# A change to a kernel

A Trainium2 kernel in Tile for eight cores. Each change is traced through the code before it is run; then its result is given, and at the end why.

## The inputs

From the reference program:

~~~python
kernel_name = 'mk_xattn_ffn_d1_seqx_r8_ecbbb5'
~~~

The reference program's inputs, by name, type and shape, before any split over the cores:

~~~text
x: bfloat16 [64, 128, 128]
ctx_768: bfloat16 [64, 77, 96]
L0_xattn_Wq: bfloat16 [128, 1024]
L0_xattn_Wk: bfloat16 [96, 1024]
L0_xattn_Wv: bfloat16 [96, 1024]
L0_xattn_Wo: bfloat16 [1024, 128]
L0_xattn_bo: bfloat16 [128]
L0_ffn_w_gate: bfloat16 [512, 128]
L0_ffn_w_up: bfloat16 [512, 128]
L0_ffn_w_down: bfloat16 [128, 512]
~~~

## The kernel

This version passes the check below.

~~~python
import concourse.bass as bass
import concourse.replica_groups as rg
from concourse import mybir
from concourse.masks import make_identity
BF = mybir.dt.bfloat16
F16 = mybir.dt.float16
F32 = mybir.dt.float32
I32 = mybir.dt.int32
ALU = mybir.AluOpType
ACTF = mybir.ActivationFunctionType
AX = mybir.AxisListType
ET = mybir.EngineType
ALL = ("core_a", "core_b", "hbm")
G = 4
NK = 77
LIMIT = 1e25
RND = 1536.0
def input_shard_spec():
    return {"x": (ALL, None, None), "ctx_768": (ALL, None, None)}
def peer(arm, logical):
    node = arm.node_id_4
    dst = rg.logical_to_physical_core_id(logical % 128, node)
    a = rg.CoreAddress.from_physical(dst)
    return a.pnc, a.rid, rg.get_dma_mask_from_physical(arm.pa.phys, dst)
def arrivals(arm):
    base, node = arm.logical - arm.logical % 8, arm.node_id_4
    me = rg.logical_to_physical_core_id(base % 128, node)
    return sum(
        rg.get_dma_mask_from_physical(rg.logical_to_physical_core_id((base + r) % 128, node), me).bit_count()
        for r in range(1, 8)
    )
def kernel(tc, ins, outs):
    nc = tc.nc
    out = outs[0]
    V, A, P, T, S = nc.vector, nc.scalar, nc.gpsimd, nc.tensor, nc.sync
    from contextlib import ExitStack
    with ExitStack() as es:
        cst = es.enter_context(tc.sbuf_pool(name="cst", bufs=1))
        wk = es.enter_context(tc.sbuf_pool(name="wk", bufs=3))
        ps = es.enter_context(tc.psum_pool(name="ps", bufs=2))
        recv = [cst.tile([128, 7, 256], BF, name=f"recv{g}") for g in range(G)]
        x_sb = cst.tile([128, G, 2, 128], BF, name="x_sb")
        ctx_sb = cst.tile([128, 5, 96], BF, name="ctx_sb")
        wq_sb = cst.tile([128, 1024], BF, name="wq_sb")
        wk_sb = cst.tile([128, 1024], BF, name="wk_sb")
        wv_sb = cst.tile([128, 1024], BF, name="wv_sb")
        wo_sb = cst.tile([128, 8, 128], BF, name="wo_sb")
        bo_sb = cst.tile([128, 128], BF, name="bo_sb")
        wf_sb = cst.tile([128, 3, 512], BF, name="wf_sb")
        x_v = ins["x"].rearrange("(g b) t d -> g (b t) d", g=G).rearrange("g (p j) d -> p g j d", j=2)
        c_v = ins["ctx_768"].rearrange("b k c -> (b k) c")
        S.dma_start(out=x_sb[:, 0:1], in_=x_v[:, 0:1])
        A.dma_start(out=ctx_sb[:, 0:4], in_=c_v[0:512].rearrange("(c p) d -> p c d", p=128))
        A.dma_start(out=ctx_sb[0:104, 4], in_=c_v[512:616])
        S.dma_start(out=wk_sb[0:96], in_=ins["L0_xattn_Wk"][:, :])
        S.dma_start(out=x_sb[:, 1:G], in_=x_v[:, 1:G])
        S.dma_start(out=wq_sb[:], in_=ins["L0_xattn_Wq"][:, :])
        A.dma_start(out=wv_sb[0:96], in_=ins["L0_xattn_Wv"][:, :])
        S.dma_start(out=wo_sb[:], in_=ins["L0_xattn_Wo"].rearrange("(c p) o -> p c o", p=128))
        S.dma_start(out=bo_sb[:], in_=ins["L0_xattn_bo"].rearrange("(o d) -> o d", o=1).to_broadcast([128, 128]))
        S.dma_start(out=wf_sb[:, 0], in_=ins["L0_ffn_w_gate"].rearrange("(p c) d -> p (c d)", c=4))
        S.dma_start(out=wf_sb[:, 1], in_=ins["L0_ffn_w_up"].rearrange("(p c) d -> p (c d)", c=4))
        S.dma_start(out=wf_sb[:, 2], in_=ins["L0_ffn_w_down"][:, :])
        idb = cst.tile([128, 128], BF, name="idb")
        make_identity(nc, idb[:])
        idh = cst.tile([128, 128], F16, name="idh")
        one0 = cst.tile([128, 128], BF, name="one0")
        V.memset(one0[:], 1.0)
        onef = cst.tile([128, 128], F32, name="onef")
        P.memset(onef[:], 1.0)
        mhalf = cst.tile([128, G, 2], F32, name="mhalf")
        V.memset(mhalf[:], -0.5)
        wake = cst.tile([128, 1], F32, name="wake")
        A.activation(wake[:], one0[:, 0:1], ACTF.Exp)
        xnT = cst.tile([128, G, 256], BF, name="xnT")
        ctxT = cst.tile([128, 616], BF, name="ctxT")
        V.memset(wk_sb[96:128], 0.0)
        V.memset(wv_sb[96:128], 0.0)
        V.memset(ctxT[96:128], 0.0)
        QT = cst.tile([128, G, 8, 256], BF, name="QT")
        KT = cst.tile([128, G, 8, 154], BF, name="KT")
        VV = cst.tile([128, 8, 16, 66], BF, name="VV")
        V.memset(VV[64:128, 0:2], 0.0)
        ptb = [cst.tile([128, 2, 4, 128], BF, name=f"ptb{i}") for i in range(3)]
        V.memset(ptb[0][64:128], 0.0)
        P.memset(ptb[1][64:128], 0.0)
        P.memset(VV[0:NK, 0:2, :, 64:65], 1.0)
        P.tensor_copy(idh[:], idb[:])
        den = cst.tile([128, 8, 2, 2, 4], F32, name="den")
        x1 = cst.tile([128, G, 2, 128], F32, name="x1")
        wgu = cst.tile([128, 2, 512], BF, name="wgu")
        wd = cst.tile([128, 4, 128], BF, name="wd")
        xo = cst.tile([128, G, 256], BF, name="xo")
        ot = cst.tile([128, G, 8, 2, 2, 64], BF, name="ot")
        mv1 = cst.tile([128, G, 2, 2], F32, name="mv1")
        rs1 = cst.tile([128, G, 2], F32, name="rs1")
        nb1 = cst.tile([128, G, 2], F32, name="nb1")
        def evac(eng, dst, src):
            if eng is A:
                A.copy(dst, src)
            else:
                V.tensor_copy(dst, src)
        def stats(dst, src, nm):
            st = wk.tile([128, 2, 6], F32, name=f"st_{nm}", tag="st")
            for j in range(2):
                V.bn_stats(st[:, j], src[:, j])
            for j in range(2):
                V.bn_aggr(dst[:, j], st[:, j])
        st1 = cst.tile([128, G, 2, 6], F32, name="st1")
        def ln1_stats(g):
            for j in range(2):
                V.bn_stats(st1[:, g, j], x_sb[:, g, j])
            for j in range(2):
                V.bn_aggr(mv1[:, g, j], st1[:, g, j])
        def ln1_rstd(gs):
            V.tensor_scalar(rs1[:, gs], mv1[:, gs, :, 1], 1e-5, None, ALU.add)
            P.tensor_tensor(rs1[:, gs], rs1[:, gs], mhalf[:, gs], ALU.pow)
        def ln1_shift(gs):
            V.scalar_tensor_tensor(nb1[:, gs], mv1[:, gs, :, 0], -1.0, rs1[:, gs], ALU.mult, ALU.mult)
        xns = {}
        def ln1_apply(g, eng):
            xn = wk.tile([128, 2, 128], BF, name=f"xn{g}", tag="xn")
            for j in range(2):
                eng.tensor_scalar(xn[:, j], x_sb[:, g, j], rs1[:, g, j:j + 1], nb1[:, g, j:j + 1], ALU.mult, ALU.add)
            xns[g] = xn
        def ln1_t(g):
            xn = xns.pop(g)
            pt = ps.tile([128, 2, 128], BF, name=f"xt{g}", tag="sm", bufs=3)
            for j in range(2):
                T.transpose(pt[:, j], xn[:, j], idb[:])
            V.tensor_copy(xnT[:, g], pt[:].rearrange("p j t -> p (j t)"))
        def ctx_t():
            pt = ps.tile([96, 616], BF, name="ctxT_ps", tag="sm", bufs=3)
            for c in range(5):
                n = 128 if c < 4 else 104
                T.transpose(pt[:, c * 128:c * 128 + n], ctx_sb[0:n, c], idb[0:n, 0:n])
            A.copy(ctxT[0:96], pt[:])
        def qt(g, c, eng):
            pq = ps.tile([128, 2, 256], F32, name=f"q{g}{c}", tag="sm", bufs=3)
            for i in range(2):
                T.matmul(pq[:, i], wq_sb[:, bass.ts(2 * c + i, 128)], xnT[:, g], start=True, stop=True)
            evac(eng, QT[:, g, 2 * c:2 * c + 2], pq[:])
        def kt(g, c, eng):
            n = 3 if c < 2 else 2
            pk = ps.tile([128, 3, 154], F32, name=f"k{g}{c}", tag="sm", bufs=3)
            for i in range(n):
                T.matmul(pk[:, i], wk_sb[:, bass.ts(3 * c + i, 128)], ctxT[:, g * 154:(g + 1) * 154], start=True, stop=True)
            evac(eng, KT[:, g, 3 * c:3 * c + n], pk[:, 0:n])
        def vv(b, i, eng):
            pv = ps.tile([NK, 512], F32, name=f"v{b}{i}", tag="sm", bufs=3)
            T.matmul(pv[:], ctxT[:, b * NK:(b + 1) * NK], wv_sb[:, bass.ts(i, 512)], start=True, stop=True)
            evac(eng, VV[0:NK, b, 8 * i:8 * i + 8, 0:64], pv[:].rearrange("k (h d) -> k h d", d=64))
        pts, ons, pTs = {}, {}, {}
        sps, oks = {}, {}
        def scores(n):
            b, c = divmod(n, 2)
            g, hb = divmod(b, 2)
            sp = [ps.tile([NK, 4, 128], F32, name=f"s{n}{s}", tag="s", bufs=3) for s in range(2)]
            for i in range(4):
                for s in range(2):
                    pr = 4 * c + i
                    rows = slice(64 * s, 64 * s + 64)
                    T.matmul(
                        sp[s][:, i].rearrange("k (j p) -> k j p", j=2),
                        KT[rows, g, pr, hb * NK:(hb + 1) * NK],
                        QT[rows, g, pr].rearrange("d (j h p) -> d j h p", j=2, h=2)[:, :, hb],
                        start=True, stop=True,
                    )
            sps[n] = sp
        def expo(n, s):
            A.activation(ptb[n % 3][0:NK, s], sps[n][s][:], ACTF.Exp, scale=0.125)
        def heads_mm(n, s):
            b, c = divmod(n, 2)
            pt = ptb[n % 3]
            o = ps.tile([128, 4, 65], F32, name=f"o{n}{s}", tag="o", bufs=2)
            for i in range(4):
                T.matmul(o[:, i], pt[:, s, i], VV[:, b, 2 * (4 * c + i) + s, 0:65], start=True, stop=True)
            V.reciprocal(den[:, b, c, s], o[:, :, 64])
            oks[n, s] = o
        def heads_norm(n, s):
            b, c = divmod(n, 2)
            o = oks.pop((n, s))
            if c == 0 and s == 0:
                ons[b] = wk.tile([128, 2, 4, 2, 64], BF, name=f"on{b}", tag="on")
            V.tensor_tensor(
                ons[b][:, c, :, s], o[:, :, 0:64],
                den[:, b, c, s].unsqueeze(2).to_broadcast([128, 4, 64]), ALU.mult,
            )
            if c == 1 and s == 1:
                g, hb = divmod(b, 2)
                ob = ons.pop(b)
                for j in range(2):
                    S.dma_start_transpose(
                        out=ot[:, g, :, j, hb],
                        in_=ob[64 * j:64 * j + 64].rearrange("p c i s d -> p (c i s d)"),
                    )
        xb = cst.tile([128, G, 2, 128], F32, name="xb")
        def bias(g):
            for j in range(2):
                P.tensor_tensor(xb[:, g, j], x_sb[:, g, j], bo_sb[:], ALU.add)
        ys = {}
        def wo_mm(g, j):
            if j == 0:
                ys[g] = ps.tile([128, 2, 128], F32, name=f"y{g}", tag="sm", bufs=3)
            for pr in range(8):
                T.matmul(ys[g][:, j], ot[:, g, pr, j].rearrange("p h t -> p (h t)"), wo_sb[:, pr], start=pr == 0, stop=pr == 7)
        def wo_add(g):
            V.tensor_tensor(x1[:, g], ys.pop(g)[:], xb[:, g], ALU.add)
        asum = cst.tile([128, 3], F32, name="asum")
        wm = cst.tile([128, 3], F32, name="wm")
        wr = cst.tile([128, 3], F32, name="wr")
        t1s = []
        def ternary_sum(w):
            V.tensor_reduce(asum[:, w:w + 1], wf_sb[:, w], AX.X, ALU.add, apply_absolute_value=True)
        def ternary_mean():
            msum = ps.tile([128, 3], F32, name="msum", tag="sm", bufs=3)
            T.matmul(msum[:], onef[:], asum[:], start=True, stop=True)
            V.tensor_scalar(wm[:], msum[:], 1.0 / 65536, 1e-5, ALU.mult, ALU.max)
        def ternary_mean2():
            V.reciprocal(wr[:], wm[:])
            for w in range(3):
                t1 = wk.tile([128, 512], F16, name=f"t1{w}", tag="t1")
                P.tensor_scalar(t1[:], wf_sb[:, w], wr[:, w:w + 1], RND, ALU.mult, ALU.add)
                t1s.append(t1)
        def ternary_clip(w):
            V.tensor_scalar(t1s[w][:], t1s[w][:], RND + 1.0, RND - 1.0, ALU.min, ALU.max)
        def ternary_b(w):
            t1 = t1s[w]
            pw = ps.tile([128, 4, 128], F16, name=f"pw{w}", tag="sm", bufs=3)
            for c in range(4):
                src = t1[:, bass.ts(c, 128)] if w < 2 else t1[:].rearrange("o (p c) -> o c p", c=4)[:, c]
                T.transpose(pw[:, c], src, idh[:])
            dst = wgu[:, w] if w < 2 else wd[:].rearrange("p c o -> p (c o)")
            V.tensor_scalar(dst, pw[:].rearrange("p c o -> p (c o)"), -RND, None, ALU.add)
        hqs, dhs = {}, {}
        mv2 = cst.tile([128, G, 2, 2], F32, name="mv2")
        st2 = cst.tile([128, G, 2, 6], F32, name="st2")
        rs2 = cst.tile([128, G, 2], F32, name="rs2")
        c2 = cst.tile([128, G, 2, 128], F32, name="c2")
        am2 = cst.tile([128, G, 2], F32, name="am2")
        ri2 = cst.tile([128, G, 2], F32, name="ri2")
        f2 = cst.tile([128, G, 2], F32, name="f2")
        dq2 = cst.tile([128, G, 3, 2], F32, name="dq2")
        q2 = cst.tile([128, 8, 128], F16, name="q2")
        qT2 = cst.tile([128, 8, 128], BF, name="qT2")
        def ln2(g):
            def stat():
                for j in range(2):
                    V.bn_stats(st2[:, g, j], x1[:, g, j])
            def aggr():
                for j in range(2):
                    V.bn_aggr(mv2[:, g, j], st2[:, g, j])
            def eps():
                V.tensor_scalar(rs2[:, g], mv2[:, g, :, 1], 1e-5, None, ALU.add)
                for j in range(2):
                    P.tensor_scalar(c2[:, g, j], x1[:, g, j], -1.0, mv2[:, g, j, 0:1], ALU.mult, ALU.add)
                P.tensor_tensor(rs2[:, g], rs2[:, g], mhalf[:, g], ALU.pow)
            def amax():
                V.tensor_reduce(am2[:, g], c2[:, g], AX.X, ALU.max, apply_absolute_value=True)
            def scale():
                V.tensor_tensor(am2[:, g], am2[:, g], rs2[:, g], ALU.mult)
            def floor():
                V.tensor_scalar(am2[:, g], am2[:, g], 1e-5, None, ALU.max)
            def recip():
                V.reciprocal(ri2[:, g], am2[:, g])
            def factor():
                V.scalar_tensor_tensor(f2[:, g], ri2[:, g], -127.0, rs2[:, g], ALU.mult, ALU.mult)
                for w in range(2):
                    P.tensor_scalar(dq2[:, g, w], am2[:, g], wm[:, w:w + 1], 1.0 / 127, ALU.mult, ALU.mult)
                P.tensor_scalar(dq2[:, g, 2], ri2[:, g], wr[:, 1:2], 1e-5, ALU.mult, ALU.mult)
            return [stat, aggr, eps, amax, scale, floor, recip, factor]
        qTs, pus, sgs, hTs = {}, {}, {}, {}
        def quant_x(t):
            g, j = divmod(t, 2)
            P.tensor_scalar(q2[:, t], c2[:, g, j], f2[:, g, j:j + 1], RND, ALU.mult, ALU.add)
        def codes_t(t):
            pq = ps.tile([128, 128], F16, name=f"pq{t}", tag="sm", bufs=3)
            T.transpose(pq[:], q2[:, t], idh[:])
            A.activation(qT2[:, t], pq[:], ACTF.Copy, bias=-RND)
        def gate_up(t):
            g, j = divmod(t, 2)
            pg = ps.tile([128, 512], F32, name=f"pg{t}", tag="s", bufs=3)
            T.matmul(pg[:], qT2[:, t], wgu[:, 0], start=True, stop=True)
            pu = ps.tile([128, 512], F32, name=f"pu{t}", tag="s", bufs=3)
            T.matmul(pu[:], qT2[:, t], wgu[:, 1], start=True, stop=True)
            sg = wk.tile([128, 512], F32, name=f"sg{t}", tag="sg")
            A.activation(sg[:], pg[:], ACTF.Silu, scale=dq2[:, g, 0, j:j + 1])
            pus[t], sgs[t] = pu, sg
        hs, ahs, ths = {}, {}, {}
        def hid_mul(t):
            h = wk.tile([128, 512], F32, name=f"h{t}", tag="h")
            V.tensor_tensor(h[:], sgs.pop(t)[:], pus.pop(t)[:], ALU.mult)
            hs[t] = h
        def hid_max(t):
            ah = wk.tile([128, 1], F32, name=f"ah{t}", tag="ah")
            V.tensor_reduce(ah[:], hs[t][:], AX.X, ALU.max, apply_absolute_value=True)
            ahs[t] = ah
        def hid_floor(t):
            g, j = divmod(t, 2)
            th = wk.tile([128, 1], F32, name=f"th{t}", tag="th")
            V.tensor_scalar(th[:], ahs.pop(t)[:], 1.0 / 127, dq2[:, g, 2, j:j + 1], ALU.mult, ALU.max)
            ths[t] = th
        def hid_q(t):
            g, j = divmod(t, 2)
            th = ths.pop(t)
            fh = wk.tile([128, 1], F32, name=f"fh{t}", tag="fh")
            V.reciprocal(fh[:], th[:])
            hq = wk.tile([128, 512], F16, name=f"hq{t}", tag="hq")
            P.tensor_scalar(hq[:], hs.pop(t)[:], fh[:], RND, ALU.mult, ALU.add)
            dh = wk.tile([128, 1], F32, name=f"dh{t}", tag="dh", bufs=4)
            P.tensor_scalar(dh[:], th[:], dq2[:, g, 1, j:j + 1], wm[:, 2:3], ALU.mult, ALU.mult)
            hqs[t], dhs[t] = hq, dh
        def hidden_t(t):
            hq = hqs.pop(t)
            ph = ps.tile([128, 4, 128], F16, name=f"ph{t}", tag="sm", bufs=3)
            for k in range(4):
                T.transpose(ph[:, k], hq[:, bass.ts(k, 128)], idh[:])
            hT = wk.tile([128, 4, 128], BF, name=f"hT{t}", tag="hTs")
            A.activation(hT[:], ph[:], ACTF.Copy, bias=-RND)
            hTs[t] = hT
        pys = {}
        def down(t):
            hT = hTs.pop(t)
            py = ps.tile([128, 128], F32, name=f"py{t}", tag="o", bufs=2)
            for k in range(4):
                T.matmul(py[:], hT[:, k], wd[:, k], start=k == 0, stop=k == 3)
            pys[t] = py
        def result(t):
            g, j = divmod(t, 2)
            V.scalar_tensor_tensor(xo[:, g, bass.ts(j, 128)], pys.pop(t)[:], dhs.pop(t)[:], x1[:, g, j], ALU.mult, ALU.add)
        gd = cst.tile([128, 4], F32, name="gd")
        gi = cst.tile([1, 1], I32, name="gi")
        def guard_part(i):
            part = den[:, 0:7] if i == 0 else den[:, 7:8]
            V.tensor_reduce(gd[:, i:i + 1], part, AX.XYZW, ALU.max)
            V.tensor_reduce(gd[:, 2 + i:3 + i], part, AX.XYZW, ALU.min)
        def guard_flags():
            V.reciprocal(gd[:, 2:4], gd[:, 2:4])
        def guard_sum():
            V.tensor_scalar(gd[:], gd[:], LIMIT, None, ALU.is_le)
            pg = ps.tile([1, 1], F32, name="guard", tag="sm", bufs=3)
            for i in range(4):
                T.matmul(pg[:], onef[:, 0:1], gd[:, i:i + 1], start=i == 0, stop=i == 3)
            V.tensor_copy(gi[:], pg[:])
        def guard_load():
            return nc.values_load(gi[:], engines=[ET.PE, ET.Activation, ET.DVE, ET.Pool, ET.SP], min_val=0, max_val=512)
        def safe_heads():
            with tc.For_i(0, G) as g:
                with tc.For_i(0, 8) as pr:
                    qz = wk.tile([128, 256], BF, name="qz", tag="qz")
                    V.tensor_copy(qz[:], QT[:, bass.ds(g, 1), bass.ds(pr, 1)].rearrange("d a b t -> d (a b t)"))
                    kz = wk.tile([128, 2, 154], BF, name="kz", tag="kz")
                    V.memset(kz[:], 0.0)
                    for s in range(2):
                        rows = slice(64 * s, 64 * s + 64)
                        V.tensor_copy(kz[rows, s], KT[rows, bass.ds(g, 1), bass.ds(pr, 1)].rearrange("d a b k -> d (a b k)"))
                    for j in range(2):
                        for hb in range(2):
                            nm = f"{j}{hb}"
                            pe = wk.tile([64, 2, NK], BF, name=f"gp{nm}", tag="gp")
                            mx = wk.tile([64, 3, 2], F32, name=f"gm{nm}", tag="gm")
                            for s in range(2):
                                sp = ps.tile([64, NK], F32, name=f"gs{nm}{s}", tag="s", bufs=3)
                                T.matmul(sp[:], qz[:, 128 * j + 64 * hb:128 * j + 64 * hb + 64], kz[:, s, hb * NK:(hb + 1) * NK], start=True, stop=True)
                                V.tensor_reduce(mx[:, 0, s:s + 1], sp[:], AX.X, ALU.max)
                                V.tensor_scalar(mx[:, 0, s:s + 1], mx[:, 0, s:s + 1], -0.125, None, ALU.mult)
                                A.activation(pe[:, s], sp[:], ACTF.Exp, scale=0.125, bias=mx[:, 0, s:s + 1])
                            V.tensor_reduce(mx[:, 1], pe[:], AX.X, ALU.add)
                            V.reciprocal(mx[:, 2], mx[:, 1])
                            pq = ps.tile([NK, 2, 64], BF, name=f"gt{nm}", tag="sm", bufs=3)
                            for s in range(2):
                                T.transpose(pq[:, s], pe[:, s], idb[0:64, 0:64])
                            pt = wk.tile([NK, 2, 64], BF, name=f"gq{nm}", tag="gq")
                            V.tensor_copy(pt[:], pq[:])
                            o = ps.tile([64, 2, 64], F32, name=f"go{nm}", tag="o", bufs=2)
                            for s in range(2):
                                vh = VV[0:NK, bass.ds(2 * g + hb, 1), bass.ds(2 * pr + s, 1), 0:64].rearrange("k a b e -> k (a b e)")
                                T.matmul(o[:, s], pt[:, s], vh, start=True, stop=True)
                            on = wk.tile([64, 2, 64], BF, name=f"gn{nm}", tag="gn")
                            for s in range(2):
                                V.tensor_scalar(on[:, s], o[:, s], mx[:, 2, s:s + 1], None, ALU.mult)
                            po = ps.tile([128, 64], BF, name=f"gr{nm}", tag="sm", bufs=3)
                            T.transpose(po[:], on[:].rearrange("t s e -> t (s e)"), idb[0:64, 0:64])
                            V.tensor_copy(ot[:, bass.ds(g, 1), bass.ds(pr, 1), j, hb].rearrange("d a b t -> d (a b t)"), po[:])
        warm = ps.tile([128, 8, 128], BF, name="warm", tag="sm", bufs=3)
        for i in range(24):
            T.transpose(warm[:, i % 8], idb[:], idb[:])
        es.enter_context(tc.manual_schedule(engines={ET.PE, ET.Activation, ET.DVE, ET.Pool}))
        nop = lambda: None
        ln1_stats(0)
        ln1_rstd(slice(0, 1))
        ln1_stats(1)
        ctx_t()
        kt(0, 0, A)
        kt(0, 1, A)
        kt(0, 2, A)
        ln1_shift(slice(0, 1))
        ln1_apply(0, V)
        ln1_t(0)
        vv(0, 0, A)
        ln1_stats(2)
        qt(0, 0, V)
        qt(0, 1, A)
        qt(0, 2, V)
        scores(0)
        expo(0, 0)
        qt(0, 3, A)
        expo(0, 1)
        ln1_stats(3)
        ln1_rstd(slice(1, G))
        vv(0, 1, V)
        ln1_shift(slice(1, G))
        ln1_apply(1, P)
        P.memset(ptb[2][64:128], 0.0)
        ln1_apply(2, P)
        ln1_apply(3, P)
        for b in range(2, 8):
            P.memset(VV[64:128, b], 0.0)
            P.memset(VV[0:NK, b, :, 64:65], 1.0)
            if b % 2:
                bias(b // 2)
        units = [[] for n in range(16)]
        units[0] = [lambda: vv(1, 0, A), lambda: vv(1, 1, V)]
        for g in range(1, G):
            units[4 * g - 4] += [lambda g=g: (ln1_t(g), kt(g, 0, A))]
            units[4 * g - 3] += [lambda g=g: kt(g, 1, A), lambda g=g: qt(g, 0, V), lambda g=g: qt(g, 1, A)]
            units[4 * g - 2] += [lambda g=g: kt(g, 2, A), lambda g=g: qt(g, 2, V), lambda g=g: qt(g, 3, A)]
            units[4 * g - 1] += [lambda g=g: vv(2 * g, 0, A), lambda g=g: vv(2 * g, 1, V), nop]
            units[4 * g] += [lambda g=g: vv(2 * g + 1, 0, A), lambda g=g: vv(2 * g + 1, 1, V)]
        units[12] += [lambda: ternary_b(0)]
        units[13] += [nop, lambda: ternary_b(1), nop]
        units[14] += [nop, lambda: ternary_b(2), nop]
        units[15] += [nop, nop, nop]
        later = [(2, lambda: ternary_sum(0)), (3, lambda: ternary_sum(1)), (4, lambda: ternary_sum(2))]
        bias(0)
        for g in range(G - 1):
            later += [(4 * g + 5, lambda g=g: wo_mm(g, 0)), (4 * g + 5, lambda g=g: wo_mm(g, 1)), (4 * g + 6, lambda g=g: wo_add(g))]
            if g == 0:
                later += [(6, ternary_mean), (6, ternary_mean2)]
            later += [(4 * g + 6, f) for f in ln2(g)]
            if g == 1:
                later += [(11, lambda w=w: ternary_clip(w)) for w in range(3)]
            if g == 1:
                later += [(12, lambda: quant_x(0)), (12, lambda: quant_x(1)), (13, lambda: quant_x(2)), (13, lambda: quant_x(3))]
        def slot(n):
            if later and later[0][0] <= n:
                later.pop(0)[1]()
        for n in range(16):
            u = units[n]
            if n < 15:
                scores(n + 1)
                expo(n + 1, 0)
            u[0]()
            heads_mm(n, 0)
            slot(n)
            if n < 15:
                expo(n + 1, 1)
            u[1]()
            heads_norm(n, 0)
            slot(n)
            heads_mm(n, 1)
            slot(n)
            u[2]()
            if n == 15:
                guard_part(1)
                slot(n)
                guard_flags()
                slot(n)
                slot(n)
                guard_sum()
            heads_norm(n, 1)
            if n == 14:
                guard_part(0)
            slot(n)
        while later:
            slot(15)
        A.activation(wake[:], wake[:], ACTF.Silu)
        ok = guard_load()
        with tc.If(ok < 512, preferred_fallthrough_block=False):
            safe_heads()
            for g in range(G - 1):
                wo_mm(g, 0)
                wo_mm(g, 1)
                wo_add(g)
                for f in ln2(g):
                    f()
            for t in range(4):
                quant_x(t)
            A.activation(wake[:], wake[:], ACTF.Silu)
        A.activation(wake[:], wake[:], ACTF.Silu)
        codes_t(0)
        codes_t(1)
        gate_up(0)
        codes_t(2)
        gate_up(1)
        hid_mul(0)
        o_v = out.rearrange("(r g b) t d -> g r (b t) d", r=8, g=G).rearrange("g r (p j) d -> g p r (j d)", j=2)
        with tc.collective(replica_groups=[list(range(8))], shared_outs=[r[:] for r in recv], sems=G) as cc:
            def send(g):
                for arm in tc.SwitchCoreId([ET.Pool, ET.SP]):
                    rank = arm.logical % 8
                    if rank == 0:
                        S.dma_start(out=o_v[g, :, 0], in_=xo[:, g])
                        cc.wait_entry_barrier(synchronizes=[recv[g][:]])
                        cc.wait_inc(cc.sems[g], arrivals(arm), acquire=[recv[g][:]])
                        S.dma_start(out=o_v[g, :, 1:8], in_=recv[g][:])
                    else:
                        pnc, rid, mask = peer(arm, arm.logical - rank)
                        cc.remote_dma(recv[g][:, rank - 1], xo[:, g], remote_sem=cc.sems[g],
                                      pid=pnc, routing_id=rid, dma_engine_mask=mask)
            for t in range(10):
                if t == 0:
                    wo_mm(3, 0)
                    wo_mm(3, 1)
                    wo_add(3)
                    late = ln2(3)
                    late.pop(0)()
                if t == 2:
                    late.pop(0)()
                if t < 8:
                    hid_max(t)
                if t < 2:
                    late.pop(0)()
                if t + 4 < 8:
                    quant_x(t + 4)
                if t + 3 < 8:
                    codes_t(t + 3)
                if t + 2 < 8:
                    gate_up(t + 2)
                if t >= 2:
                    down(t - 2)
                if t + 1 < 8:
                    hid_mul(t + 1)
                if t < 2:
                    late.pop(0)()
                if t < 8:
                    hid_floor(t)
                if t < 2:
                    late.pop(0)()
                if t >= 2:
                    result(t - 2)
                if t < 8:
                    hid_q(t)
                if 1 <= t < 9:
                    hidden_t(t - 1)
                if t >= 3 and t % 2:
                    send((t - 3) // 2)
~~~

## The check

Each version is built for the chip and then run in the instruction-level simulator with its race detector on. The run must end, and the outputs must be finite and agree with the reference within bounds. A version can fail by a data race, a semaphore race, a deadlock, NaN or inf, wrong values, a read of memory that it has not written, or a refusal by the build. The simulator fills memory that was never written with NaN and refuses most reads of bytes that still belong to an earlier tile. Tile gives a tile its slot at its first write; tiles of one tag take their slots in the order in which the code first writes them, while other ready work may be reordered; a deadlock over slots is found when the kernel is built.

## Change 1, to the kernel above

~~~diff
--- before.py
+++ after.py
@@ -231,7 +231,7 @@
                 src = t1[:, bass.ts(c, 128)] if w < 2 else t1[:].rearrange("o (p c) -> o c p", c=4)[:, c]
                 T.transpose(pw[:, c], src, idh[:])
             dst = wgu[:, w] if w < 2 else wd[:].rearrange("p c o -> p (c o)")
-            V.tensor_scalar(dst, pw[:].rearrange("p c o -> p (c o)"), -RND, None, ALU.add)
+            A.activation(dst, pw[:].rearrange("p c o -> p (c o)"), ACTF.Copy, bias=-RND)
         hqs, dhs = {}, {}
         mv2 = cst.tile([128, G, 2, 2], F32, name="mv2")
         st2 = cst.tile([128, G, 2, 6], F32, name="st2")
@@ -243,6 +243,9 @@
         dq2 = cst.tile([128, G, 3, 2], F32, name="dq2")
         q2 = cst.tile([128, 8, 128], F16, name="q2")
         qT2 = cst.tile([128, 8, 128], BF, name="qT2")
+        sg2 = cst.tile([128, 3, 512], F32, name="sg2")
+        h2 = cst.tile([128, 3, 512], F32, name="h2")
+        ah2 = cst.tile([128, 8], F32, name="ah2")
         def ln2(g):
             def stat():
                 for j in range(2):
@@ -277,36 +280,31 @@
             pq = ps.tile([128, 128], F16, name=f"pq{t}", tag="sm", bufs=3)
             T.transpose(pq[:], q2[:, t], idh[:])
             A.activation(qT2[:, t], pq[:], ACTF.Copy, bias=-RND)
-        def gate_up(t):
+        def gate_up(t, again=False):
             g, j = divmod(t, 2)
-            pg = ps.tile([128, 512], F32, name=f"pg{t}", tag="s", bufs=3)
+            pg = ps.tile([128, 512], F32, name=f"pg{t}{again}", tag="s", bufs=3)
             T.matmul(pg[:], qT2[:, t], wgu[:, 0], start=True, stop=True)
-            pu = ps.tile([128, 512], F32, name=f"pu{t}", tag="s", bufs=3)
-            T.matmul(pu[:], qT2[:, t], wgu[:, 1], start=True, stop=True)
-            sg = wk.tile([128, 512], F32, name=f"sg{t}", tag="sg")
-            A.activation(sg[:], pg[:], ACTF.Silu, scale=dq2[:, g, 0, j:j + 1])
-            pus[t], sgs[t] = pu, sg
-        hs, ahs, ths = {}, {}, {}
+            if t not in pus:
+                pus[t] = ps.tile([128, 512], F32, name=f"pu{t}{again}", tag="s", bufs=3)
+            T.matmul(pus[t][:], qT2[:, t], wgu[:, 1], start=True, stop=True)
+            A.activation(sg2[:, t % 3], pg[:], ACTF.Silu, scale=dq2[:, g, 0, j:j + 1])
+        ths = {}
         def hid_mul(t):
-            h = wk.tile([128, 512], F32, name=f"h{t}", tag="h")
-            V.tensor_tensor(h[:], sgs.pop(t)[:], pus.pop(t)[:], ALU.mult)
-            hs[t] = h
+            V.tensor_tensor(h2[:, t % 3], sg2[:, t % 3], pus.pop(t)[:], ALU.mult)
         def hid_max(t):
-            ah = wk.tile([128, 1], F32, name=f"ah{t}", tag="ah")
-            V.tensor_reduce(ah[:], hs[t][:], AX.X, ALU.max, apply_absolute_value=True)
-            ahs[t] = ah
+            V.tensor_reduce(ah2[:, t:t + 1], h2[:, t % 3], AX.X, ALU.max, apply_absolute_value=True)
         def hid_floor(t):
             g, j = divmod(t, 2)
             th = wk.tile([128, 1], F32, name=f"th{t}", tag="th")
-            V.tensor_scalar(th[:], ahs.pop(t)[:], 1.0 / 127, dq2[:, g, 2, j:j + 1], ALU.mult, ALU.max)
+            V.tensor_scalar(th[:], ah2[:, t:t + 1], 1.0 / 127, dq2[:, g, 2, j:j + 1], ALU.mult, ALU.max)
             ths[t] = th
-        def hid_q(t):
+        def hid_q(t, eng):
             g, j = divmod(t, 2)
             th = ths.pop(t)
             fh = wk.tile([128, 1], F32, name=f"fh{t}", tag="fh")
             V.reciprocal(fh[:], th[:])
             hq = wk.tile([128, 512], F16, name=f"hq{t}", tag="hq")
-            P.tensor_scalar(hq[:], hs.pop(t)[:], fh[:], RND, ALU.mult, ALU.add)
+            eng.tensor_scalar(hq[:], h2[:, t % 3], fh[:], RND, ALU.mult, ALU.add)
             dh = wk.tile([128, 1], F32, name=f"dh{t}", tag="dh", bufs=4)
             P.tensor_scalar(dh[:], th[:], dq2[:, g, 1, j:j + 1], wm[:, 2:3], ALU.mult, ALU.mult)
             hqs[t], dhs[t] = hq, dh
@@ -316,7 +314,11 @@
             for k in range(4):
                 T.transpose(ph[:, k], hq[:, bass.ts(k, 128)], idh[:])
             hT = wk.tile([128, 4, 128], BF, name=f"hT{t}", tag="hTs")
-            A.activation(hT[:], ph[:], ACTF.Copy, bias=-RND)
+            if t < 7:
+                A.activation(hT[:], ph[:], ACTF.Copy, bias=-RND)
+            else:
+                A.activation(hT[:, 0:2], ph[:, 0:2], ACTF.Copy, bias=-RND)
+                V.tensor_scalar(hT[:, 2:4], ph[:, 2:4], -RND, None, ALU.add)
             hTs[t] = hT
         pys = {}
         def down(t):
@@ -360,7 +362,7 @@
                             pe = wk.tile([64, 2, NK], BF, name=f"gp{nm}", tag="gp")
                             mx = wk.tile([64, 3, 2], F32, name=f"gm{nm}", tag="gm")
                             for s in range(2):
-                                sp = ps.tile([64, NK], F32, name=f"gs{nm}{s}", tag="s", bufs=3)
+                                sp = ps.tile([64, NK], F32, name=f"gs{nm}{s}", tag="sm", bufs=3)
                                 T.matmul(sp[:], qz[:, 128 * j + 64 * hb:128 * j + 64 * hb + 64], kz[:, s, hb * NK:(hb + 1) * NK], start=True, stop=True)
                                 V.tensor_reduce(mx[:, 0, s:s + 1], sp[:], AX.X, ALU.max)
                                 V.tensor_scalar(mx[:, 0, s:s + 1], mx[:, 0, s:s + 1], -0.125, None, ALU.mult)
@@ -438,8 +440,8 @@
             if g == 0:
                 later += [(6, ternary_mean), (6, ternary_mean2)]
             later += [(4 * g + 6, f) for f in ln2(g)]
-            if g == 1:
-                later += [(11, lambda w=w: ternary_clip(w)) for w in range(3)]
+            if g == 0:
+                later += [(8, lambda w=w: ternary_clip(w)) for w in range(3)]
             if g == 1:
                 later += [(12, lambda: quant_x(0)), (12, lambda: quant_x(1)), (13, lambda: quant_x(2)), (13, lambda: quant_x(3))]
         def slot(n):
@@ -471,10 +473,18 @@
             heads_norm(n, 1)
             if n == 14:
                 guard_part(0)
+                codes_t(0)
+                codes_t(1)
             slot(n)
+        A.activation(wake[:], wake[:], ACTF.Silu)
+        gate_up(0)
+        codes_t(2)
+        codes_t(3)
         while later:
             slot(15)
-        A.activation(wake[:], wake[:], ACTF.Silu)
+        hid_mul(0)
+        gate_up(1)
+        hid_max(0)
         ok = guard_load()
         with tc.If(ok < 512, preferred_fallthrough_block=False):
             safe_heads()
@@ -486,14 +496,11 @@
                     f()
             for t in range(4):
                 quant_x(t)
-            A.activation(wake[:], wake[:], ACTF.Silu)
-        A.activation(wake[:], wake[:], ACTF.Silu)
-        codes_t(0)
-        codes_t(1)
-        gate_up(0)
-        codes_t(2)
-        gate_up(1)
-        hid_mul(0)
+                codes_t(t)
+            gate_up(0, True)
+            hid_mul(0)
+            hid_max(0)
+            gate_up(1, True)
         o_v = out.rearrange("(r g b) t d -> g r (b t) d", r=8, g=G).rearrange("g r (p j) d -> g p r (j d)", j=2)
         with tc.collective(replica_groups=[list(range(8))], shared_outs=[r[:] for r in recv], sems=G) as cc:
             def send(g):
@@ -508,39 +515,47 @@
                         pnc, rid, mask = peer(arm, arm.logical - rank)
                         cc.remote_dma(recv[g][:, rank - 1], xo[:, g], remote_sem=cc.sems[g],
                                       pid=pnc, routing_id=rid, dma_engine_mask=mask)
+            late = [lambda: wo_add(3)] + ln2(3)
+            spots = {1: 1, 2: 4, 3: 4}
             for t in range(10):
-                if t == 0:
+                n = spots.get(t, 0)
+                def step():
+                    nonlocal n
+                    if n > 0:
+                        late.pop(0)()
+                        n -= 1
+                if t == 4:
+                    codes_t(6)
+                    codes_t(7)
+                if t + 2 < 8:
+                    gate_up(t + 2)
+                if t == 1:
                     wo_mm(3, 0)
                     wo_mm(3, 1)
-                    wo_add(3)
-                    late = ln2(3)
-                    late.pop(0)()
-                if t == 2:
-                    late.pop(0)()
+                if 1 <= t < 8:
+                    hid_max(t)
+                if t > 1:
+                    step()
+                if t + 1 < 8:
+                    hid_mul(t + 1)
+                if t > 1:
+                    step()
                 if t < 8:
-                    hid_max(t)
-                if t < 2:
-                    late.pop(0)()
-                if t + 4 < 8:
-                    quant_x(t + 4)
-                if t + 3 < 8:
-                    codes_t(t + 3)
-                if t + 2 < 8:
-                    gate_up(t + 2)
+                    hid_floor(t)
+                if t > 1:
+                    step()
                 if t >= 2:
                     down(t - 2)
-                if t + 1 < 8:
-                    hid_mul(t + 1)
-                if t < 2:
-                    late.pop(0)()
-                if t < 8:
-                    hid_floor(t)
-                if t < 2:
-                    late.pop(0)()
-                if t >= 2:
                     result(t - 2)
                 if t < 8:
-                    hid_q(t)
+                    hid_q(t, V if t == 7 else P)
+                step()
+                if t in (0, 3):
+                    quant_x(4 + 2 * (t // 3))
+                    quant_x(5 + 2 * (t // 3))
+                if t == 0:
+                    codes_t(4)
+                    codes_t(5)
                 if 1 <= t < 9:
                     hidden_t(t - 1)
                 if t >= 3 and t % 2:
~~~

### Trace

1. The hunks in order.
 - `ternary_b`: the subtract of RND goes from V to A, PSUM F16 tile `pw` (tag "sm") to bf16 `wgu`/`wd`.
 - New `cst` tiles `sg2`, `h2` [128,3,512] F32 and `ah2` [128,8] F32.
 - `gate_up` takes `again`, reuses `pus[t]` if it is live; sg/h/ah become `sg2[:, t % 3]`, `h2[:, t % 3]`, `ah2[:, t]`. `hid_q` takes an engine.
 - `hidden_t(7)` splits one PSUM tile between A and V.
 - `safe_heads`: `sp` goes from tag "s" to "sm".
 - `later`: clips move to label 8, under g == 0.
 - Loop: `codes_t(0)`, `codes_t(1)` at n=14; gate_up, codes, hid_mul and hid_max come ahead of `guard_load`.
 - The If recomputes them; Silu wakes after and inside it go.
 - Collective loop: new order with `late`, `spots`, `step`.

2. Are q2 rows 0..3 and the clips emitted before their readers? The list runs: sums (2,3,4); wo_mm(0) twice (5); wo_add, mean, mean2 and eight of ln2(0) (6); three clips (8); wo_mm(1) twice (9); wo_add and eight of ln2(1) (10); quant 0,1 (12), 2,3 (13); wo_mm(2) twice (13); wo_add and eight of ln2(2) (14). There are four slots per n. n=6: wo_add, mean, mean2, stat. n=7: aggr, eps, amax, scale. n=8: floor, recip, factor, clip0. n=9: clip1, clip2, wo_mm(1,0), wo_mm(1,1). n=10: wo_add, stat, aggr, eps. n=11: amax, scale, floor, recip. n=12: factor, quant 0, quant 1. n=13: quant 2, quant 3, wo_mm(2,0), wo_mm(2,1). n=14: wo_add, stat, aggr, then codes 0 and 1, then eps. n=15: amax, scale, floor, with recip and factor in the guard slots. So quant 0 and 1 precede codes by two trips, and quant 2 and 3 precede `codes_t(2)`. All clips end at n=9, while `ternary_b(0)` is `units[12][2]`. The order holds.

3. Is `ternary_b` on A legal? The source is PSUM F16, the target bf16 SBUF, bias an immediate with Copy, the form `codes_t` already takes. The Trainium skill's PSUM page allows ScalarE reads of any dtype there. 1535..1537 minus 1536 is exact in fp32, so the ternary values stay.

4. Tag "s", three slots, PE in written order. scores(15) takes two at n=14; `expo(15,0)` and `expo(15,1)` follow at n=14 on A. After the loop `gate_up(0)` takes pg0 and pu0; pg0 ends with its Silu. `hid_mul(0)` on V ends pu0 and is written before `gate_up(1)`, whose pg1 and pu1 need only accesses already issued. pu1 then stays live over the If, so one slot is held.

5. Inside the If, does the held slot starve anything? `gs` tiles are now "sm": two of them, then `gt` and `gr`, each freed by an A exp or V copy before the next matters; three slots serve. `gate_up(0, True)`: key 0 was popped, so a new pu0True is made; pg0True and pu0True plus pu1 make three. `hid_mul(0)` pops pu0True. `gate_up(1, True)` makes pg1True in the slot pg0True left after its Silu, and key 1 is present, so the second matmul rewrites pu1 with start=True. No cycle.

6. Does the recompute cover everything speculative? Order in the If: new `ot`, wo_mm/wo_add/ln2 for g 0..2, quant and codes 0..3, gate_up 0, h2[0], ah2[0], then gate_up 1 with sg2[1] and pu1. The change puts qT2 0..3, sg2 0..1, h2[0], ah2[0] and pu1 ahead of the guard; each is rewritten. Group 3 is used only at t=1, after the If. Nothing stale remains.

7. Collective loop, t=0: `gate_up(2)` takes pg2, pu2 beside pu1: three. `hid_mul(1)` frees pu1. `hid_floor(0)` reads ah2[0], written by the earlier `hid_max(0)`. quant 4,5 use f2[:,2], factored at n=15; codes 4,5 follow. t=1: `gate_up(3)` reads qT2[3], from before the guard; its slots are those of pg2 and pu1. t=2: `gate_up(4)` after codes 4. Last, t=5: `gate_up(7)`, codes 7 written at t=4.

8. Does `late` finish before group 3 is quantised? It has 1+8 entries and spots give 1+4+4. At t=1 only the final `step()` acts: wo_add(3), after both wo_mm(3). t=2: stat, aggr, eps, amax. t=3: scale, floor, recip, and factor in the final step, ahead of quant 6,7 in the same trip. At t=4 codes 6,7 precede `gate_up(6)`, whose dq2[:,3] is also written. `nonlocal n` binds kernel's own `n`, which exists.

9. Ring reuse by t % 3. sg2: gate_up(t+2) overwrites the data of t-1, last read by hid_mul(t-1), two trips earlier. h2: hid_mul(t+1) overwrites t-2, last read by hid_q(t-2) on Pool, issued earlier; hid_max(t-2) is earlier too. These are cross-engine WARs on one tile, and Tile tracks WAR from access history and emits the semaphores. hid_max(1) at t=1 follows hid_mul(1) at t=0. Middle trip t=4: hid_mul(5) writes h2[2], whose reader hid_q(2) was issued at t=2.

10. Smaller tags. dh, four slots: result(t-2) precedes hid_q(t), so at most two live then a third. hq(t-1) is consumed by hidden_t(t-1) in trip t. hT(t-2) is read by down(t-2) before hT(t-1) is written. py is freed by result at once. y3 in "sm" ends at wo_add(3) before ph0.

11. Does `hidden_t(7)` collide? `ph` is 4·128·2 = 1024 bytes, one bank; A reads [:,0:2] and V reads [:,2:4] on all partitions. The Trainium skill's PSUM page says ScalarE-read against VectorE-read on one bank and quadrant raises PSUM_COLLISION, disjoint columns included. The accesses are two engines on one tile, and Tile's bank tracker serializes every same-bank pair of two engines within a tensor, so V waits for A. The hT halves are disjoint and together cover what down(7) reads.

12. `hid_q(7, V)`: F32 SBUF in, pointer scalar fh and immediate RND, F16 SBUF out; operands all start at partition 0. send(g) at t=3,5,7,9 follows result(2g+1) in the same trip. sg2 and h2 take 12 KiB, replacing two three-slot 2 KiB tags: no growth. Removed Silu wakes wrote only `wake`, with no reader that matters; table loads are placed when the kernel is built.

13. Nothing stays open. The riskiest new access is the A/V split of `ph` in hidden_t(7), closed by same-bank serialization within a tensor; next is pu1 held over the If, closed by `if t not in pus` and the slot count of three. The forecast is a pass.

Verdict before the run: it passes the check (chance of passing: 86 in 100).

### Result

The version passed the check.

## Why change 1 passed

A near version deadlocked:

~~~text
concourse.bass_interp.DeadlockException: Deadlock detected!
Tile gs000_1123 (needed by I-1091, BassTileLoopBlock from kernel.py::350) is waiting for a slot of tag 's' of pool 'ps' (bufs=3); only 1 of that tag's slots is held (by pu1False_1072), but this control-flow block can't start until as many are free as its body uses.
If the tiles on a line above must be live at the same time, raise bufs= for their tag or give some of them another tag.
Core 0 deadlocked waiting for tile slot gs000_1123 (space=PSUM, bytes=262144, tag=Some("s_ps_101")) in instruction I-1091
[cut]
~~~

From that version to this one:

~~~diff
--- before.py
+++ after.py
@@ -363,5 +363,5 @@
                             mx = wk.tile([64, 3, 2], F32, name=f"gm{nm}", tag="gm")
                             for s in range(2):
-                                sp = ps.tile([64, NK], F32, name=f"gs{nm}{s}", tag="s", bufs=3)
+                                sp = ps.tile([64, NK], F32, name=f"gs{nm}{s}", tag="sm", bufs=3)
                                 T.matmul(sp[:], qz[:, 128 * j + 64 * hb:128 * j + 64 * hb + 64], kz[:, s, hb * NK:(hb + 1) * NK], start=True, stop=True)
                                 V.tensor_reduce(mx[:, 0, s:s + 1], sp[:], AX.X, ALU.max)
~~~

The place where it could most easily have broken is the tile `pu1`. `gate_up(1)` now stands before `ok = guard_load()`, and its second matmul fills `pus[1]`, a tile of tag "s" with `bufs=3`. Its reader, `hid_mul(1)`, comes only in the collective loop at t == 0, so one slot of "s" stays held across the whole `tc.If` with the loops of `safe_heads`.

The line that keeps this right is `sp = ps.tile([64, NK], F32, name=f"gs{nm}{s}", tag="sm", bufs=3)`. The near version had `tag="s"` there, and its message names the result: `gs000_1123` waits for tag 's', one slot is "held (by pu1False_1072)", and "this control-flow block can't start until as many are free as its body uses". That rule comes from the message: a loop block asks for its slots of a tag at entry. With two free slots the body's demand was not met, and the holder is released only after the block.

With "sm" the loops use no slot of "s". No "sm" tile is live there: `codes_t`, `ternary_b` and the guard evacuate theirs before. Inside the If, `if t not in pus` makes `gate_up(1, True)` rewrite `pu1`; `gate_up(0, True)` needs the two others.

In the kernel before the change every `gate_up` stood after the If, so nothing held "s".

The trace in hindsight. Steps 4 and 5 decided it: step 4 saw that `pu1` "stays live over the If, so one slot is held", and step 5 moved on to the `sp` tag. Step 5 judged by order of release inside the body ("each freed by an A exp or V copy before the next matters"); the message shows that a loop block that does not use the held tile needs its slots free at entry, a rule the trace did not have. The pass settles that "sm" has them.

Step 10 is false in "result(t-2) precedes hid_q(t), so at most two live then a third": after `hid_q(t)` the live dh are t-1 and t, two in all.

Step 13 is false where it calls `pu1` over the If "closed by `if t not in pus` and the slot count of three": the near version had both and deadlocked. The tag of `sp` closes it.

Step 11's doubt about A and V on `ph` is closed by Tile's same-bank serialization; the simulator pass proves nothing more for the chip.

To carry over. When work that leaves a PSUM tile live is moved ahead of a Tile loop whose body does not use that tile, such as the one inside the If here, count for each tag the slots held across it against what the block's body uses, since such a block starts only when those are free.
